# Transformer layer with attention, gated feed-forward and layer norms in split precision

A Trainium2 kernel in raw Bass, and a series of changes to it. Each change is traced through the code, then its result is given.

The kernel builds one instruction list per engine in a `Queue`. `put` appends an instruction and, unless `sig` is false, returns a token of semaphore and count, and `wait` turns tokens into `wait_ge`, so a wait can only name an instruction that has already been queued. A first phase normalizes eight tiles of 512 rows and projects them to queries, keys, values and gate columns; each fp32 operand is split into a high and a low part and multiplied in three matmuls. A second phase runs eight blocks of attention: scores in PSUM banks 0 to 3, the product with the values in banks 4 and 5, then row sums and the output projection. A third phase runs the feed-forward layer and the final normalization. SBUF buffers are placed by hand at fixed offsets and reuse each other's bytes, so the tokens and the offsets together keep them apart.

## The inputs

The reference program's inputs, by name, type and shape:

~~~text
L0_attn_x: float32 [2, 2048, 1024]
L0_attn_Wqkv: float32 [1024, 768]
L0_attn_bqkv: float32 [768]
L0_attn_Wo: float32 [256, 1024]
L0_attn_bo: float32 [1024]
L0_ffn_gate_w: float32 [1024, 8]
L0_ffn_up_w: float32 [1024, 2048]
L0_ffn_down_w: float32 [2048, 1024]
L0_ffn_fc1_w: float32 [1024, 512]
L0_ffn_fc2_w: float32 [512, 1024]
L0_ffn_expert_w: float32 [512, 512]
L0_ffn_ln_gamma: float32 [1024]
L0_ffn_ln_beta: float32 [1024]
~~~

## The kernel

This version passes the check below. Parts that the changes do not touch are left out, as marked.

~~~python
from contextlib import ExitStack
import numpy as np
import concourse.bass as bass
from concourse import mybir
from concourse.alu_op_type import AluOpType as ALU
F32 = mybir.dt.float32
F32R = mybir.dt.float32r
AF = mybir.ActivationFunctionType
AX = mybir.AxisListType.X
EPS = 1e-5
KB = 1024
BASE = 1152
class Queue:
    def __init__(self, sem):
        self.sem, self.count, self.ops, self.known = sem, 0, [], {}
    def wait(self, *toks):
        for sem, val in toks:
            if self.known.get(sem.name, 0) < val:
                self.known[sem.name] = val
                self.ops.append(lambda e, s=sem, v=val: e.wait_ge(s, v))
    def put(self, fn, *toks, sig=True):
        self.wait(*toks)
        if not sig:
            self.ops.append(fn)
            return None
        self.count += 1
        self.ops.append(lambda e: fn(e).then_inc(self.sem, 1))
        return (self.sem, self.count)
    def emit(self, e):
        for op in self.ops:
            op(e)
class Slot:
    def __init__(self, sem):
        self.sem, self.n = sem, 0
def transformer_layer(nc, x, wqk, wv, bqk, bv, wo, woT, bo, boc, gate, upfc, dn, expT, fc2, gamma, beta, out):
    ctx = ExitStack()
    sem = lambda name: ctx.enter_context(nc.semaphore(name))
    slab = ctx.enter_context(nc.sbuf_tensor("slab", [128, 229344 - BASE], mybir.dt.uint8))
    psum = ctx.enter_context(nc.psum_tensor("psum", [128, 4096], F32))
    def at(name, shape, dt, kb):
        return nc.alloc_sbuf_tensor_at(name, shape, dt, offset=BASE + int(kb * KB))
    def bank(b, n=512):
        return psum[:, 512 * b:512 * b + n]
    pe, act, dve, pool, sp = (Queue(sem(n)) for n in ("s_pe", "s_act", "s_dve", "s_pool", "s_sp"))
    slots = {}
    def slot(name):
        if name not in slots:
            slots[name] = Slot(sem("d_" + name))
        return slots[name]
    def dma(dst, src, sl, *toks):
        s = slot(sl)
        s.n += 16
        sp.wait(*toks)
        sp.ops.append(lambda e: e.dma_start(dst, src).then_inc(s.sem, 16))
        return (s.sem, s.n)
    def A(o, i, f, *toks, **kw):
        return act.put(lambda e: e.activation(o, i, f, **kw), *toks)
    def TT(o, a, b, op, *toks, q=None):
        return (q or dve).put(lambda e: e.tensor_tensor(o, a, b, op=op), *toks)
    def TS(o, a, s1, s2, op0, op1, *toks, q=None):
        return (q or dve).put(lambda e: e.tensor_scalar(o, a, s1, s2, op0=op0, op1=op1), *toks)
    def STT(o, a, s, b, op0, op1, *toks):
        return dve.put(lambda e: e.scalar_tensor_tensor(o, a, s, b, op0=op0, op1=op1), *toks)
    def CP(o, i, *toks):
        return dve.put(lambda e: e.tensor_copy(o, i), *toks)
    def mm(o, w, m, start, stop, *toks, sig=False, **kw):
        return pe.put(lambda e: e.matmul(o, w, m, start=start, stop=stop, **kw), *toks, sig=sig)
    def f(ap):
        return ap.bitcast(F32)
    class Plan:
        def __init__(self):
            self.at = {}
        def add(self, n, fn, *a):
            self.at.setdefault(n, []).append(lambda: fn(*a))
        def run(self, n):
            for fn in self.at.pop(n, ()):
                fn()
    qk_s = nc.dram_tensor("qk_s", (8, 4, 128, 512), F32).ap()
    v_s = nc.dram_tensor("v_s", (4096, 264), F32).ap()
    att_s = nc.dram_tensor("att_s", (4096, 1032), F32).ap()
    x1b_s = nc.dram_tensor("x1b_s", (4096, 1024), F32).ap()
    e2_s = nc.dram_tensor("e2_s", (2, 4, 128, 512), F32).ap()
    def perm(ap, t):
        return ap[512 * t:512 * t + 512].rearrange("(g t r) h -> t g r h", g=4, t=4)
    xP = [perm(x, t) for t in range(8)]
    attP = [perm(att_s, t) for t in range(8)]
    gxP = [perm(v_s, t) for t in range(8)]
    x1bP = [perm(x1b_s, t) for t in range(8)]
    outP = [perm(out, t) for t in range(8)]
    pos = [220 * KB + 736]
    def small(name, shape, dt=F32):
        t = nc.alloc_sbuf_tensor_at(name, shape, dt, offset=BASE + pos[0])
        pos[0] += (int(np.prod(shape[1:])) * 4 + 31) // 32 * 32
        assert BASE + pos[0] <= 229344
        return t
    idn = small("idn", [128, 128])
    bqs = small("bqs", [128, 4])
    pw = small("pw", [128, 4])
    st = small("st", [128, 4, 12])
    mvA, veA, rA, tA = (small(n, s) for n, s in (("mvA", [128, 4, 2]), ("veA", [128, 4]), ("rA", [128, 4]), ("tA", [128, 4])))
    mvZ, veZ, rZ, tZ = (small(n, s) for n, s in (("mvZ", [128, 4, 2]), ("veZ", [128, 4]), ("rZ", [128, 4]), ("tZ", [128, 4])))
    stz = small("stz", [128, 4, 12])
    m4 = small("m4", [128, 4])
    rinv = small("rinv", [128, 4])
    rsum = small("rsum", [128, 4])
    mx8 = small("mx8", [128, 8])
    lg = small("lg", [128, 8])
    s4 = small("s4", [128, 2, 4])
    GR = small("GR", [128, 8, 8])
    mv1 = small("mv1", [128, 32, 2])
    SG = small("SG", [128, 2, 8])
    GX = small("GX", [128, 8])
    ga, gc, gb = small("ga", [128, 8]), small("gc", [128, 8]), small("gb", [128, 1])
    one = small("one", [128, 1])
    def fill(t, v):
        return pool.put(lambda e: e.memset(t, v))
    def diag(t, base, n, *toks):
        return pool.put(lambda e: e.affine_select(
            out=t, in_=t, compare_op=ALU.not_equal, fill=1.0, base=base, pattern=[[-1, n]],
            channel_multiplier=1), *toks)
    t_i = fill(idn[:, :], 0.0)
    t_pw = fill(pw[:, :], -0.5)
    t_one = fill(one[:, :], 1.0)
    t_idn = diag(idn[:, :], 0, 128, t_i)
    def bn(src, dst, *toks):
        return dve.put(lambda e: e.bn_stats(dst, src), *toks)
    def aggr(mv, s, *toks):
        return dve.put(lambda e: e.bn_aggr(mv, s), *toks)
    def rstd(mv, ve, r, tm, a, b, *toks):
        V, R, T = ve[:, a:b], r[:, a:b], tm[:, a:b]
        k = TS(V, mv[:, a:b, 1], EPS, None, ALU.add, ALU.bypass, *toks, q=pool)
        k = TT(R, V, pw[:, a:b], ALU.pow, k, t_pw, q=pool)
        for _ in range(1):
            k = TT(T, R, R, ALU.mult, k, q=pool)
            k = TT(T, T, V, ALU.mult, k, q=pool)
            k = TS(T, T, -0.5, 1.5, ALU.mult, ALU.add, k, q=pool)
            k = TT(R, R, T, ALU.mult, k, q=pool)
        return k
    ETH, ETL = (at(n, [128, 4, 512], F32R, o) for n, o in (("ETH", 0), ("ETL", 8)))
# ... lines 140 to 142 left out
    ETR = at("ETR", [128, 4, 512], F32, 192.5)
    WQH, WQL = (at(n, [128, 4, 8, 128], F32R, o) for n, o in (("WQH", 64), ("WQL", 80)))
    WVH, WVL = (at(n, [128, 8, 264], F32R, o) for n, o in (("WVH", 96), ("WVL", 104.25)))
    WQR = at("WQR", [128, 4, 8, 128], F32, 144.5)
    WVR = at("WVR", [128, 8, 256], F32, 160.5)
    XA = [(at(f"XA{i}h", [128, 8, 512], F32R, 112.5 + 32 * i), at(f"XA{i}l", [128, 8, 512], F32R, 128.5 + 32 * i))
          for i in range(2)]
    RAW = at("RAW", [128, 4, 1024], F32, 176.5)
    T0 = at("T0", [128, 32, 4, 32], F32, 192.5)
    OUT = at("OUT", [128, 3, 512], F32, 208.5)
    bvb = at("bvb", [128, 264], F32, 214.5)
    STG = at("STG", [128, 2, 512], F32, 215.75)
    KH, KL = (at(n, [128, 2, 2048], F32R, o) for n, o in (("KH", 0), ("KL", 16)))
    VH, VL = (at(n, [128, 16, 256], F32R, o) for n, o in (("VH", 32), ("VL", 48)))
    QA = [(at(f"Q{i}h", [128, 2, 512], F32R, 112.5 + 8 * i), at(f"Q{i}l", [128, 2, 512], F32R, 116.5 + 8 * i))
          for i in range(2)]
    SA = at("SA", [128, 10, 1024], F32, 64)
    mx = at("mx", [128, 1024], F32, 176.6875)
    MB = at("MB", [128, 512], F32, 180.6875)
    ld_x = {}
    def load_x(t, tt, *toks):
        ld_x[t, tt] = dma(RAW[:, tt, :], xP[t][tt], f"raw{tt}", *toks)
    ld_e, ld_f = {}, {}
    def load_e(mt):
        ld_e[mt] = dma(ETR[:, mt, :], expT[:, mt, :], f"et{mt}")
    def load_f(mt, nh):
        ns = slice(512 * nh, 512 * nh + 512)
        ld_f[mt, nh] = dma(F2R[:, mt, ns], fc2[:, mt, ns], f"f2{mt}{nh}")
    for mt in range(2):
        load_e(mt)
        load_f(mt, 0)
    load_x(0, 0)
    load_e(2)
    load_f(2, 0)
    load_x(0, 1)
    load_e(3)
    load_f(3, 0)
    load_x(0, 2)
    load_x(0, 3)
    for mt in range(4):
        load_f(mt, 1)
    ld_bq = dma(bqs[:, :], bqk, "bq")
    ld_g = dma(GR[:, :, :], gate, "gr")
    t_bv0 = dve.put(lambda e: e.memset(bvb[:, 256:264], 0.0))
    ld_bv = dma(bvb[:, 0:256], bv.rearrange("(a n) -> a n", a=1).to_broadcast([128, 256]), "bv")
    ld_wq = [dma(WQR[:, i], wqk[i], f"wq{i}") for i in range(4)]
    ld_wv = dma(WVR[:, :, :], wv, "wv")
    def split(h, lo, src, *toks):
        a = A(h, src, AF.Copy, *toks)
        hi_tok[0] = a
        return TT(lo, src, f(h), ALU.subtract, a)
    hi_tok = {}
    dev_t = {}
    rs1, nrm1, tr1, sh1, xs1 = {}, {}, {}, {}, {}
    def ln_stats(t, tt):
        bn(RAW[:, tt, 0:512], st[:, tt, 0:6], ld_x[t, tt])
        k = bn(RAW[:, tt, 512:1024], st[:, tt, 6:12])
        rs1[t, tt] = aggr(mv1[:, 4 * t + tt, :], st[:, tt, :], k)
    def ln_rstd(t, a, b):
        k = rstd(mv1[:, 4 * t:4 * t + 4], veA, rA, tA, a, b, rs1[t, b - 1], *dev_t.values())
        dev_t[0] = TT(mv1[:, 4 * t + a:4 * t + b, 1], veA[:, a:b], rA[:, a:b], ALU.mult, k, q=pool)
        for tt in range(a, b):
            rs1[t, tt] = k
    def ln_norm(t, tt):
        nrm1[t, tt] = TS(RAW[:, tt, :], RAW[:, tt, :], mv1[:, 4 * t + tt, 0:1], rA[:, tt:tt + 1],
                         ALU.subtract, ALU.mult, rs1[t, tt])
    def ln_tr(t, tt, *free):
        tr1[t, tt] = dve.put(lambda e: e.transpose(
            T0[:, :, tt, :], RAW[:, tt, :].rearrange("p (j c) -> p j c", c=32)), nrm1[t, tt], *free)
    def shuffle(t0, dst, g, m, sl, *toks):
        src = t0[32 * g:32 * g + 32].rearrange("p (j m) t r -> p m j (t r)", m=4)[:, m]
        return dma(f(dst[32 * m:32 * m + 32, :, 128 * g:128 * g + 128]), src, sl, *toks)
    def ln_shuffle(t, n, *free):
        for m in range(4):
            sh1[t] = shuffle(T0, XA[t % 2][1], n, m, "shuf", tr1[t, 3], *free)
    def x_split(t, n):
        h, lo = XA[t % 2]
        xs1[t, n] = split(h[:, 2 * n:2 * n + 2, :], lo[:, 2 * n:2 * n + 2, :], f(lo[:, 2 * n:2 * n + 2, :]), sh1[t])
    e_sp, f_sp, wsp, hi_t = {}, {}, {}, {}
    def e_split(mt):
        e_sp[mt] = split(ETH[:, mt, :], ETL[:, mt, :], ETR[:, mt, :], ld_e[mt])
    def f_split(mt, nh):
        ns = slice(512 * nh, 512 * nh + 512)
        f_sp[mt, nh] = split(F2H[:, mt, ns], F2L[:, mt, ns], F2R[:, mt, ns], ld_f[mt, nh])
        hi_t[mt, nh] = hi_tok[0]
    def wq_split(i):
        wsp[i] = split(WQH[:, i], WQL[:, i], WQR[:, i], ld_wq[i])
    def wv_split(n):
        wsp[4] = split(WVH[:, 4 * n:4 * n + 4, 0:256], WVL[:, 4 * n:4 * n + 4, 0:256], WVR[:, 4 * n:4 * n + 4], ld_wv)
        if n == 1:
            wsp[4] = split(WVH[:, :, 256:264], WVL[:, :, 256:264], GR[:, :, :], ld_g)
    t_e2, ev_e2 = {}, {}
    def e2_mm(mt, nh):
        def parts(lt):
            return (bank(4 * nh + lt), ETH[:, mt, 128 * lt:128 * lt + 128], ETL[:, mt, 128 * lt:128 * lt + 128],
                    F2H[:, mt, 512 * nh:512 * nh + 512], F2L[:, mt, 512 * nh:512 * nh + 512])
        if mt == 0:
            for lt in range(4):
                o, eh, el, fh, fl = parts(lt)
                mm(o, eh, fh, True, False, hi_t[mt, nh])
        for lt in range(4):
            o, eh, el, fh, fl = parts(lt)
            if mt > 0:
                mm(o, eh, fh, False, False, e_sp[mt], f_sp[mt, nh])
            mm(o, eh, fl, False, False, f_sp[mt, nh])
            t_e2[nh, lt] = mm(o, el, fh, False, mt == 3, e_sp[mt], sig=(mt == 3))
    def e2_evac(nh, a, on_act):
        b0 = 4 * nh + 2 * a
        dst, src = E2O[nh][:, 2 * a:2 * a + 2, :], psum[:, 512 * b0:512 * b0 + 1024].rearrange("p (a n) -> p a n", a=2)
        toks = (t_e2[nh, 2 * a + 1],) + ((f_sp[3, 1],) if nh else ())
        t = A(dst, src, AF.Copy, *toks) if on_act else CP(dst, src, *toks)
        ev_e2[nh, a] = t
        for lt in (2 * a, 2 * a + 1):
            st_e2[nh] = dma(e2_s[nh, lt], E2O[nh][:, lt, :], f"e2{nh}", t)
    st_e2 = {}
    xt_pe, xt_ev = {}, {}
    def xt_tr(u, a):
        for c in range(2):
            k, b = 2 * a + c, 4 * u + 2 * (a % 2) + c
            for tt in range(4):
                o = bank(b).rearrange("p (g t r) -> p t g r", g=4, t=4)[:, tt]
                i = RAW[:, tt, 128 * k:128 * k + 128]
                prev = xt_ev[u, a - 2] if a >= 2 else ev_e2[u, a]
                xt_pe[u, a] = pe.put(lambda e, o=o, i=i: e.transpose(o, i, idn[:, :]), nrm1[u, tt], t_idn, prev,
                                  sig=(c == 1 and tt == 3))
    def xt_evac(u, a, *free):
        b = 4 * u + 2 * (a % 2)
        src = psum[:, 512 * b:512 * b + 1024].rearrange("p (a n) -> p a n", a=2)
        h, lo = XA[u]
        xs1[u, a] = split(h[:, 2 * a:2 * a + 2, :], lo[:, 2 * a:2 * a + 2, :], src, xt_pe[u, a], *free)
        xt_ev[u, a] = xs1[u, a]
# ... lines 274 to 331 left out
    def out_slot():
        s = out_n[0] % 3
        out_n[0] += 1
        return s
    def pe_qk(t, i, half):
        h, lo = XA[t % 2]
        for k in range(4 * half, 4 * half + 4):
            prev = ev_qk[t - 1, i] if t else xt_ev[0, 2 + i // 2]
            mm(bank(i), WQH[:, i, k, :], h[:, k, :], k == 0, False, wsp[i], xs1[t, k // 2], prev)
            mm(bank(i), WQH[:, i, k, :], lo[:, k, :], False, False)
            t_pqk[t, i] = mm(bank(i), WQL[:, i, k, :], h[:, k, :], False, k == 7, sig=(k == 7))
    def ev_qk_f(t, i):
        s = out_slot()
        ev_qk[t, i] = A(OUT[:, s, :], bank(i), AF.Identity, t_pqk[t, i], ld_bq, *out_tok.get(s, ()), bias=bqs[:, i:i + 1])
        out_at[t, i] = s
    def st_qk_f(t, i):
        s = out_at[t, i]
        st_qk[t, i] = dma(qk_s[t, i], OUT[:, s, :], f"out{s}", ev_qk[t, i])
        out_tok[s] = (st_qk[t, i],)
# ... lines 351 to 363 left out
    def ev_v_f(t, tt):
        s = out_slot()
        ev_v[t, tt] = TT(OUT[:, s, 0:264], bank(4 + tt, 264), bvb[:, :], ALU.add, t_pv[t, tt], ld_bv, t_bv0, *out_tok.get(s, ()))
        out_at[t, 4 + tt] = s
    def st_v_f(t, tt):
        s = out_at[t, 4 + tt]
        st_v[t, tt] = dma(v_s[512 * t + 128 * tt:512 * t + 128 * tt + 128], OUT[:, s, 0:264], f"out{s}", ev_v[t, tt])
        out_tok[s] = (st_v[t, tt],)
# ... lines 372 to 386 left out
    def kv_split(b, what, k, *free):
        s = stg[b, what, k]
        if what == "k":
            h, lo = KH[:, :, 256 * k:256 * k + 256], KL[:, :, 256 * k:256 * k + 256]
        else:
            h, lo = VH[:, 2 * k:2 * k + 2, :], VL[:, 2 * k:2 * k + 2, :]
        b2 = stg["bufs"][s].rearrange("p (a n) -> p a n", a=2)
        kv_sp[b, what, k] = split(h, lo, b2, kv_ld[b, what, k], *free)
        stg["free"][s] = (kv_sp[b, what, k],)
    kv_ld = {}
    q_sp, q_ld = {}, {}
    def q_load_a(i, d):
        s = d
        q_ld[i, d] = dma(stg["bufs"][s], qk_s[i, d], f"{stg['pre']}{s}", st_qk[i, d], *stg["free"].get(s, ()))
    def q_split_a(i, d):
        q_sp[i] = split(QA[i % 2][0][:, d, :], QA[i % 2][1][:, d, :], stg["bufs"][d], q_ld[i, d], t_pv[6, 3])
        stg["free"][d] = (q_sp[i],)
# ... lines 404 to 421 left out
    def sa(i, k):
        return (8 * i + k) % 10
    sa_free = {}
    def ev_S(i, k):
        s = sa(i, k)
        S_ev[i, k] = A(SA[:, s, :], psum[:, 1024 * (k % 2):1024 * (k % 2) + 1024], AF.Copy, S_pe[i, k], *sa_free.get(s, ()))
    def mx_op(i, k, *toks):
        s = SA[:, sa(i, k), :]
        if k == 0:
            mx_t[i, k] = CP(mx[:, :], s, S_ev[i, k], *toks)
        else:
            mx_t[i, k] = TT(mx[:, :], mx[:, :], s, ALU.max, S_ev[i, k], mx_t[i, k - 1])
    def m_fold(i):
        mxf[i] = TT(mx[:, 0:512], mx[:, 0:512], mx[:, 512:1024], ALU.max, mx_t[i, 7])
    m4_t = {}
    def m_tr(i):
        for j in range(4):
            o, s = bank(2)[:, 128 * j:128 * j + 128], mx[:, 128 * j:128 * j + 128]
            t = pe.put(lambda e, o=o, s=s: e.transpose(o, s, idn[:, :]), mxf[i], S_ev[i, 7], t_idn, sig=(j == 3))
        m4_t[i] = dve.put(lambda e: e.tensor_reduce(m4[:, :], bank(2).rearrange("p (a b) -> p a b", b=128), axis=AX, op=ALU.max), t)
    def m_bc(i, *free):
        for j in range(4):
            o, s = bank(3)[:, 128 * j:128 * j + 128], m4[:, j:j + 1].to_broadcast([128, 128])
            t = pe.put(lambda e, o=o, s=s: e.transpose(o, s, idn[:, :]), m4_t[i], sig=(j == 3))
        MB_t[i] = A(MB[:, :], bank(3), AF.Copy, t, *free)
    sub_t, exp_t, ph_t, pl_t, acc_t, pv_t = {}, {}, {}, {}, {}, {}
    def P_sub(i, k):
        s = SA[:, sa(i, k), :].rearrange("p (c n) -> p c n", c=2)
        mb = MB[:, :].rearrange("p (o n) -> p o n", o=1).to_broadcast([128, 2, 512])
        sub_t[i, k] = TT(s, s, mb, ALU.subtract, MB_t[i], S_ev[i, k])
    def P_exp(i, k):
        s = SA[:, sa(i, k), :]
        exp_t[i, k] = A(s, s, AF.Exp, sub_t[i, k], scale=1.0 / 16.0)
    plan = Plan()
    for t in range(8):
# ... lines 457 to 471 left out
    for u in range(2, 8):
# ... lines 473 to 477 left out
        for tt in range(4):
            plan.add(10 + tt // 2 if u == 2 else b + 4 + tt // 2, ln_norm, u, tt)
            plan.add(10 + tt // 2 if u == 2 else b + 6 + tt // 2,
                     lambda u=u, tt=tt: ln_tr(u, tt, *((sh1[u - 1],) if u > 2 else ())))
        for n in range(4):
            plan.add(12 * (u - 1) + n, lambda u=u, n=n: ln_shuffle(u, n, t_pv[u - 2, 3]))
            plan.add(12 * (u - 1) + 7 + n, x_split, u, n)
    todo = [(w, k) for k in range(8) for w in "kv"]
    for j, (w, k) in enumerate(todo):
        n = 12 * (4 + j // 6) + 5 + j % 6
        plan.add(n, kv_load, 0, w, k)
# ... lines 489 to 503 left out
            pe_v(t, n - 8)
        if g == 92:
            m_tr(0)
        if g == 93:
            m_bc(0)
            P_sub(0, 0)
        plan.run(g)
        if g == 94:
            P_exp(0, 0)
            P_sub(0, 1)
    plan.run(96)
    t_A = t_pv[7, 3]
    PP = [(at(f"PH{i}", [128, 2, 512], F32R, o), at(f"PL{i}", [128, 2, 512], F32R, o + 4)) for i, o in enumerate((128.5, 136.5, 104))]
    WOH, WOL = (at(n, [128, 2, 1032], F32R, o) for n, o in (("WOH", 144.5), ("WOL", 152.5625)))
    WOR = at("WOR", [128, 2, 1024], F32, 160.625)
    WOT = at("WOT", [128, 8, 256], F32, 168.625)
    OH, OL = (at(n, [128, 2, 512], F32R, o) for n, o in (("OH", 160.625), ("OL", 164.625)))
    ATT = at("ATT", [128, 2, 1032], F32, 168.625)
    acc = at("acc", [128, 1024], F32, 182.6875)
    QR = at("QR", [128, 2, 512], F32, 186.6875)
    KVR = at("KVR", [128, 2, 512], F32, 190.6875)
    LA = at("LA", [128, 1032], F32, 190.6875)
    BO = at("BO", [128, 1024], F32, 194.71875)
    LX = at("LX", [128, 1024], F32, 198.71875)
    gred, boc_s = at("gred", [128, 2, 8], F32, 200.71875), at("boc_s", [128, 8], F32, 200.875)
    GW, WGS = at("GW", [128, 8, 8], F32, 198.71875), at("WGS", [8, 256], F32, 199.71875)
    T2 = at("T2", [128, 32, 4, 32], F32, 204.71875)
    stg = {"n": 0, "free": {}, "bufs": [KVR[:, 0, :], KVR[:, 1, :]], "pre": "kvr"}
    ld_bo = dma(BO[:, :], bo.rearrange("(a n) -> a n", a=1).to_broadcast([128, 1024]), "bo", sh1[7])
    ld_wo = dma(WOR[:, :, :], wo, "wo", t_A)
    wo_sp = {}
    def wo_split(d):
        wo_sp[d] = split(WOH[:, d, 0:1024], WOL[:, d, 0:1024], WOR[:, d, :], ld_wo)
    ld_boc = dma(boc_s[:, :], boc, "boc", sh1[7])
    ld_wot = dma(WOT[:, :, :], woT, "wot", t_A)
    wg = {}
    def gate_sums():
        ge = GR[:, :, :].rearrange("p k e -> p e k")
        bc = boc_s[:, :].rearrange("p (k o) -> p k o", o=1).to_broadcast([128, 8, 8])
        a = TT(GW[:, :, :], GR[:, :, :], bc, ALU.mult, ld_g, ld_boc, sh1[7])
        dve.put(lambda e: e.tensor_reduce(gred[:, 0, :], ge, axis=AX, op=ALU.add))
        wg["a"] = dve.put(lambda e: e.tensor_reduce(gred[:, 1, :], GW[:, :, :].rearrange("p k e -> p e k"), axis=AX, op=ALU.add), a)
    def gate_sums2():
        k = mm(bank(7, 16), one[:, :].to_broadcast([128, 128]), gred[:, :, :].rearrange("p a e -> p (a e)"), True, True,
               wg["a"], t_one, ev_v[7, 3], sig=True)
        wg["sg"] = CP(SG[:, :, :].rearrange("p a e -> p (a e)"), bank(7, 16), k)
    def wo_gate1():
        for k in range(8):
            t = mm(bank(6)[0:8, 0:256], GR[:, k, :], WOT[:, k, :], k == 0, k == 7, ld_g, ld_wot, ev_v[7, 2], sig=(k == 7))
        wg[0] = A(WGS[:, :], bank(6)[0:8, 0:256], AF.Copy, t, sh1[7])
    def wo_gate2():
        for d in range(2):
            o, i = bank(6)[:, 256 + 8 * d:264 + 8 * d], WGS[:, 128 * d:128 * d + 128]
            t = pe.put(lambda e, o=o, i=i: e.transpose(o, i, idn[0:8, 0:8]), wg[0], sig=(d == 1))
        src = bank(6)[:, 256:272].rearrange("p (d e) -> p d e", d=2)
        wo_sp[1] = wg[1] = split(WOH[:, :, 1024:1032], WOL[:, :, 1024:1032], src, t)
    def q_load(i):
        q_ld[i] = dma(QR[:, :, :], qk_s[i, 0:2].rearrange("d p n -> p d n"), "qr", st_qk[i, 0], st_qk[i, 1],
                      q_sp[i - 1] if i > 2 else tr1[7, 3])
    def q_split(i):
        q_sp[i] = split(QA[i % 2][0][:, :, :], QA[i % 2][1][:, :, :], QR[:, :, :], q_ld[i], S_pe[i - 2, 7])
    def pslot(i, k):
        return PP[(8 * i + k) % 3]
    def pfree(i, k):
        n = 8 * i + k - 3
        return (pv_t[n // 8, n % 8],) if n >= 0 else (t_A,)
    def P_h(i, k):
        s = SA[:, sa(i, k), :].rearrange("p (c n) -> p c n", c=2)
        ph_t[i, k] = A(pslot(i, k)[0][:, :, :], s, AF.Copy, exp_t[i, k], *pfree(i, k))
    def P_l(i, k):
        s = SA[:, sa(i, k), :].rearrange("p (c n) -> p c n", c=2)
        h, lo = pslot(i, k)
        pl_t[i, k] = TT(lo[:, :, :], s, f(h[:, :, :]), ALU.subtract, ph_t[i, k], *pfree(i, k))
        sa_free[sa(i, k)] = (pl_t[i, k], ph_t[i, k])
    def P_acc(i, k):
        s = SA[:, sa(i, k), :]
        if k == 0:
            acc_t[i, k] = CP(acc[:, :], s, exp_t[i, k], *((rs_t[i - 1],) if i else (tr1[7, 3],)))
        else:
            acc_t[i, k] = TT(acc[:, :], acc[:, :], s, ALU.add, exp_t[i, k], acc_t[i, k - 1])
    def pe_PV(i, k):
        b = i // 4
        h, lo = pslot(i, k)
        for d in range(2):
            o = bank(4 + d)
            for c in range(2):
                kt = 2 * k + c
                toks = [pl_t[i, k], kv_sp[b, "v", k]]
                if k == 0 and i > 0:
                    toks += [att_ev[i - 1, 9]]
                if k == 0 and i == 0:
                    toks += [ev_v[7, 0], ev_v[7, 1]]
                ds = slice(128 * d, 128 * d + 128)
                mm(o, VH[:, kt, ds], h[:, c, :], k == 0 and c == 0, False, *toks)
                mm(o, VH[:, kt, ds], lo[:, c, :], False, False)
                last = d == 1 and c == 1
                pv_t[i, k] = mm(o, VL[:, kt, ds], h[:, c, :], False, k == 7 and c == 1, sig=last)
    oh_t = {}
    rs_t, o_t, rinv_t, accf, wo_pe, att_ev, att_st = {}, {}, {}, {}, {}, {}, {}
    def acc_fold(i):
        accf[i] = TT(acc[:, 0:512], acc[:, 0:512], acc[:, 512:1024], ALU.add, acc_t[i, 7])
    def row_sums(i):
        for tt in range(4):
            toks = [accf[i]]
            if i > 0:
                toks.append(att_ev[i - 1, 11])
            else:
                toks.append(wg["sg"])
            o, a = bank(7)[:, 128 * tt:128 * tt + 128], acc[:, 128 * tt:128 * tt + 128]
            rs_t[i] = pe.put(lambda e, o=o, a=a: e.transpose(o, a, idn[:, :]), *toks, sig=(tt == 3))
    def row_inv(i):
        k = dve.put(lambda e: e.tensor_reduce(rsum[:, :], bank(7).rearrange("p (a b) -> p a b", b=128), axis=AX, op=ALU.add), rs_t[i])
        rinv_t[i] = dve.put(lambda e: e.reciprocal(rinv[:, :], rsum[:, :]), k, *((att_ev[i - 1, 11],) if i else ()))
    def o_evac_h(i):
        src = psum[:, 2048:3072].rearrange("p (d n) -> p d n", d=2)
        toks = [pv_t[i, 7], *((wo_pe[i - 1, 11],) if i else (wo_sp[1], wo_sp[0]))]
        oh_t[i] = A(OH[:, :, :], src, AF.Copy, *toks)
    def o_evac_l(i):
        src = psum[:, 2048:3072].rearrange("p (d n) -> p d n", d=2)
        o_t[i] = TT(OL[:, :, :], src, f(OH[:, :, :]), ALU.subtract, oh_t[i])
    def pe_wo(i, g):
        tt, c = divmod(g, 3)
        o = bank(4 + g % 4, 344)
        ts_, ns = slice(128 * tt, 128 * tt + 128), slice(344 * c, 344 * c + 344)
        if g >= 4:
            prev = att_ev[i, g - 4]
        elif g == 3:
            prev = rinv_t[i]
        else:
            prev = att_ev[i - 1, 10] if i else wg[1]
        toks = [o_t[i], wo_sp[1], prev]
        for d in range(2):
            mm(o, OH[:, d, ts_], WOH[:, d, ns], d == 0, False, *toks)
            mm(o, OH[:, d, ts_], WOL[:, d, ns], False, False)
            wo_pe[i, g] = mm(o, OL[:, d, ts_], WOH[:, d, ns], False, d == 1, sig=(d == 1))
    def ev_wo(i, g):
        tt, c = divmod(g, 3)
        n = 4 * i + tt
        toks = [wo_pe[i, g], rinv_t[i]]
        if n >= 2:
            toks.append(att_st[(n - 2) // 4, (n - 2) % 4])
        att_ev[i, g] = A(ATT[:, n % 2, 344 * c:344 * c + 344], bank(4 + g % 4, 344), AF.Copy, *toks, scale=rinv[:, tt:tt + 1])
        if c == 2:
            r = 512 * i + 128 * tt
            att_st[i, tt] = dma(att_s[r:r + 128, :], ATT[:, n % 2, :], f"att{n % 2}", att_ev[i, g])
    XH, XL = at("XH", [128, 8, 512], F32R, 0), at("XL", [128, 8, 512], F32R, 16)
    def ln2_shuffle(t, g, m, *free):
        sh2[t] = shuffle(T2, XL, g, m, "shuf2", ln2_tr[t, 3], *free)
    def x2_split(t, n):
        xs2[t, n] = split(XH[:, 2 * n:2 * n + 2, :], XL[:, 2 * n:2 * n + 2, :], f(XL[:, 2 * n:2 * n + 2, :]), sh2[t])
    ln2_tr, sh2, x1b_st, xs2 = {}, {}, {}, {}
    gl_t, gm_t, s4_t = {}, {}, {}
    def ln2_tasks(t, tt, lx_free=(), la_free=tuple, t2_free=(), beta_now=False):
        s = {}
        def load():
            prev = 4 * t + tt - 1
            p = (prev // 4, prev % 4)
            s["x"] = dma(LX[:, :], xP[t][tt], "lx", *((ln2_tr[p],) if prev >= 0 else ()), *lx_free)
            s["a"] = dma(LA[:, :], attP[t][tt], "la", *(att_st[t, q] for q in range(4)),
                         *((x1b_st[p], gl_t[p]) if prev >= 0 else ()), *la_free())
            s["g"] = dma(GX[:, :], gxP[t][tt][:, :, 256:264], "gx", *(st_v[t, q] for q in range(4)),
                         *((gl_t[p],) if prev >= 0 else ()))
        def add1():
            s["k"] = TT(LX[:, :], LX[:, :], BO[:, :], ALU.add, s["x"], ld_bo)
        def add2():
            s["k"] = TT(LX[:, :], LX[:, :], LA[:, 0:1024], ALU.add, s["k"], s["a"])
            if beta_now:
                s["b"] = dma(LA[:, 0:1024], beta.rearrange("(a n) -> a n", a=1).to_broadcast([128, 1024]), "la", s["k"])
        def st1():
            bn(LX[:, 0:512], st[:, tt, 0:6], s["k"])
            s["st"] = bn(LX[:, 512:1024], st[:, tt, 6:12])
        def st2():
            k = aggr(mvA[:, tt, :], st[:, tt, :], s["st"])
            s["r"] = rstd(mvA, veA, rA, tA, tt, tt + 1, k, dev_t[0])
        def gate():
            k = TS(ga[:, :], GX[:, :], mv1[:, 4 * t + tt, 1:2], None, ALU.mult, ALU.bypass, s["g"], q=pool)
            k = TT(ga[:, :], ga[:, :], LA[:, 1024:1032], ALU.add, k, s["a"], q=pool)
            k2 = TT(gb[:, :], mv1[:, 4 * t + tt, 0:1], mvA[:, tt, 0:1], ALU.subtract, s["r"], q=pool)
            k2 = TS(gc[:, :], SG[:, 0, :], gb[:, :], None, ALU.mult, ALU.bypass, k2, wg["sg"], q=pool)
            k = TT(ga[:, :], ga[:, :], gc[:, :], ALU.add, k, k2, q=pool)
            k = TT(ga[:, :], ga[:, :], SG[:, 1, :], ALU.add, k, q=pool)
            prev = 4 * t + tt - 1
            k = TS(lg[:, :], ga[:, :], rA[:, tt:tt + 1], None, ALU.mult, ALU.bypass, k,
                   *((gm_t[prev],) if prev >= 0 else ()), q=pool)
            gl_t[t, tt] = k
        def top2():
            k = dve.put(lambda e: e.max(mx8[:, :], lg[:, :]), gl_t[t, tt])
            gm_t[4 * t + tt] = k
            s4_t[t] = TT(s4[:, t % 2, tt:tt + 1], mx8[:, 0:1], mx8[:, 1:2], ALU.add, k)
        def addb():
            if beta_now:
                s["w"] = TT(LA[:, 0:1024], LX[:, :], LA[:, 0:1024], ALU.add, s["b"], s["k"])
            else:
                s["w"] = TT(LA[:, 0:1024], LX[:, :], BETA[:, :], ALU.add, s["k"], ld_beta)
        def store():
            x1b_st[t, tt] = dma(x1bP[t][tt], LA[:, 0:1024], "la", s["w"])
        def norm():
            s["n"] = TS(LX[:, :], LX[:, :], mvA[:, tt, 0:1], rA[:, tt:tt + 1], ALU.subtract, ALU.mult, s["r"])
        def trans():
            ln2_tr[t, tt] = dve.put(lambda e: e.transpose(
                T2[:, :, tt, :], LX[:, :].rearrange("p (j c) -> p j c", c=32)), s["n"], *t2_free)
        return [load, add1, add2, st1, st2, gate, addb, norm, trans, top2, store]
    def P_exph(i, k):
        P_exp(i, k)
        P_h(i, k)
    def P_accl(i, k):
        P_acc(i, k)
        P_l(i, k)
    w_ld, w_sp, w_pe = {}, {}, {}
    WR = [(at(f"WH{n}", [128, 512], F32R, o), at(f"WL{n}", [128, 512], F32R, o + 2))
          for n, o in enumerate((112, 116, 120, 124, 80, 84))]
    WRAW = [at(f"WRAW{n}", [128, 512], F32, o) for n, o in enumerate((202.71875, 186.6875, 188.6875, 176.6875, 178.6875))]
    def chain(i, k):
        return (ph_t[i, k], pl_t[i, k], acc_t[i, k])
    def ring_free(c):
        r = c % 6
        if c >= 6:
            return (w_pe[c - 6],)
        if r < 4:
            return (S_pe[7, 7],)
        return chain(6, 6 + r - 4)
    def w_load(c):
        t, n = divmod(c, 80)
        if n < 40:
# ... lines 728 to 733 left out
        if c >= 5:
            toks += (w_sp[c - 5],)
        elif c < 3:
            toks += (q_sp[7], sh1[7])
        else:
            toks += (m4_t[7],)
        w_ld[c] = dma(WRAW[c % 5][:, :], src, f"w{c % 5}", *toks)
    def w_split(c):
        h, lo = WR[c % 6]
        w_sp[c] = split(h[:, :], lo[:, :], WRAW[c % 5][:, :], w_ld[c], *ring_free(c))
    done = [0, 0]
    def advance(c):
        while done[1] <= min(c + 5, 639):
            while done[0] <= min(done[1] + 4, 639):
                w_load(done[0])
                done[0] += 1
            w_split(done[1])
            done[1] += 1
    def w_first(n):
        w_load(n)
        done[0] += 1
    plan = Plan()
    plan.add(0, wo_split, 0)
    plan.add(15, lambda: stg["free"].update({0: (x1b_st[0, 0],), 1: (x1b_st[0, 0],)}))
    plan.add(1, wo_split, 1)
    plan.add(1, gate_sums)
    plan.add(3, gate_sums2)
    plan.add(4, wo_gate1)
    plan.add(5, wo_gate2)
    for i in range(2, 8):
        plan.add(8 * (i - 2) + 2, q_load, i)
        plan.add(8 * (i - 2) + 4, q_split, i)
    for k in range(8):
        plan.add(16 + k, kv_load, 1, "k", k)
        plan.add(18 + k, lambda k=k: kv_split(1, "k", k, S_pe[3, k]))
        plan.add(25 + k, kv_load, 1, "v", k)
        plan.add(27 + k, lambda k=k: kv_split(1, "v", k, pv_t[3, k]))
    for tt, b in enumerate((9, 34, 41, 48)):
        beside = ln2_tasks(0, tt, lx_free=(sh1[7],), la_free=lambda tt=tt: (kv_sp[0, "v", 7], sh1[7]) if tt == 0 else (kv_sp[1, "v", 7],),
                           t2_free=(*(st_v[7, c] for c in range(4)), *(st_qk[7, c] for c in range(4)), q_sp[1]),
                           beta_now=True)
        for n, task in zip((0, 1, 1, 2, 3, 3, 3, 4, 4, 4, 4), beside):
            plan.add(b + n, task)
# ... lines 777 to 780 left out
    def pv_step(i, k):
        pe_PV(i, k)
        if k + 2 < 8:
            P_exph(i, k + 2)
        if k + 3 < 8:
            P_sub(i, k + 3)
        if k + 2 < 8:
            P_accl(i, k + 2)
        if k == 6:
            acc_fold(i)
# ... lines 791 to 836 left out
                    mx_op(i + 2, 0)
            if i == 6:
                if g in (0, 2, 4):
                    advance(g // 2 - 5)
                if g >= 8:
                    x2_split(0, g - 8)
    HP = [(at(f"HH{p}", [128, 4, 2, 128], F32R, o), at(f"HL{p}", [128, 4, 2, 128], F32R, o + 4))
          for p, o in enumerate((92, 64, 72, 32, 40, 48, 56, 100, 128, 136))]
    RT = at("RT", [128, 4, 2, 128], F32, 88)
    GAMMA, BETA = at("GAMMA", [128, 1024], F32, 144), at("BETA", [128, 1024], F32, 148)
    SB = at("SB", [128, 4, 128], F32, 156)
    Z = at("Z", [128, 4, 1024], F32, 160.125)
    RES = [at("RES0", [128, 1024], F32, 108), at("RES1", [128, 1024], F32, 180.6875)]
    h_t, hp_free = {}, {}
    up_pe, up_ev, dn_pe, z_ev, fin = {}, {}, {}, {}, {}
    def set0(t):
        return 0 if t % 2 == 0 else 4
    def up_chunk(t, n, *extra):
        p, kq = divmod(n, 4)
        h, lo = WR[(80 * t + n) % 6]
        b0 = set0(t) + 2 * (p % 2)
        toks = [w_sp[80 * t + n], xs2[t, kq], *extra]
        if p >= 2:
            toks.append(up_ev[t, p - 2])
        elif t > 0:
            toks += [z_ev[t - 1, 0, (2 * (p % 2)) // 2]]
        for kk in range(2):
            k = 2 * kq + kk
            for c in range(2):
# ... lines 866 to 869 left out
                last = kk == 1 and c == 1
                w_pe[80 * t + n] = mm(o, lo[:, ws], XH[:, k, :], False, k == 7, sig=last)
        if kq == 3:
            up_pe[t, p] = w_pe[80 * t + n]
    def h_free(t, p):
        if t > 0:
            return (dn_pe[t - 1, 1, 2 * p + 1],)
        if p == 0:
            return chain(7, 1) + chain(7, 2)
        if p == 1:
            return chain(7, 4) + chain(7, 5)
        if p == 2:
            return chain(7, 6) + chain(7, 7)
        return chain(7, 3) + (pv_t[7, 7],)
    rt_free = {}
    def up_evac1(t, p):
# ... lines 886 to 893 left out
        else:
            a = A(dst, src, AF.Copy, up_pe[t, p], *free)
            up_ev[t, p] = a
            sb = SB[:, :, :].rearrange("p t (o n) -> p t o n", o=1).to_broadcast([128, 4, 2, 128])
            h_t[t, p] = TT(RT[:, :, :, :], RT[:, :, :, :], sb, ALU.mult, a, sb_t[t])
    def up_evac2(t, p):
        hh, hl = HP[p]
        h_t[t, p] = split(hh[:, :, :, :], hl[:, :, :, :], RT[:, :, :, :], h_t[t, p], *h_free(t, p))
        rt_free[0] = (h_t[t, p],)
    def dn_tile(t, n, tt, last):
# ... lines 904 to 910 left out
        if j == 0:
            if nh == 0:
                toks += [sb_t[t]] + ([z_ev[t - 1, 1, tt // 2]] if t > 0 else [att_ev[7, 10], att_ev[7, 11], o_t[7]])
            else:
                toks += [up_ev[t, 8 + tt // 2]]
        mm(o, hh[:, tt, j % 2, :], h[:, :], j == 0, False, *toks)
        mm(o, hh[:, tt, j % 2, :], lo[:, :], False, False)
        w_pe[c] = mm(o, hl[:, tt, j % 2, :], h[:, :], False, j == 19, sig=last)
    def dn_chunk(t, n):
        for tt in range(4):
            dn_tile(t, n, tt, last=(tt == 3))
        dn_pe[t, (n - 40) // 20, (n - 40) % 20] = w_pe[80 * t + n]
    z_free = {}
    def z_evac(t, nh, hf):
        b0 = (4 - set0(t)) if nh == 0 else set0(t)
        src = psum[:, 512 * (b0 + 2 * hf):512 * (b0 + 2 * hf) + 1024].rearrange("p (a n) -> p a n", a=2)
        z_ev[t, nh, hf] = A(Z[:, 2 * hf:2 * hf + 2, 512 * nh:512 * nh + 512], src, AF.Copy, dn_pe[t, nh, 19],
                            *z_free.get(2 * hf, ()), *z_free.get(2 * hf + 1, ()))
    bz = {}
    def z_stat(t, nh, tt):
        bz[t, nh, tt] = bn(Z[:, tt, 512 * nh:512 * nh + 512], stz[:, tt, 6 * nh:6 * nh + 6], z_ev[t, nh, tt // 2],
                           *((bz[t, 0, tt],) if nh else ()))
    res_ld, res_free, ag_t = {}, {}, {}
    def res_load(t, tt):
        s = tt % 2
        res_ld[t, tt] = dma(RES[s][:, :], x1bP[t][tt], f"res{s}", x1b_st[t, tt], *res_free.get(s, (att_ev[7, 11], rs_t[7], sub_t[7, 7])))
    def z_fin(t, a, b):
        for tt in range(a, b):
            k = ag_t[t, tt] = aggr(mvZ[:, tt, :], stz[:, tt, :], bz[t, 1, tt])
        k = rstd(mvZ, veZ, rZ, tZ, a, b, k)
        for tt in range(a, b):
            fin[t, tt] = k
    def z_out1(t, tt):
        z = Z[:, tt, :]
        out1[t, tt] = STT(z, z, mvZ[:, tt, 0:1], GAMMA[:, :], ALU.subtract, ALU.mult, ag_t[t, tt], ld_gamma)
    out1 = {}
    def z_out2(t, tt):
        z = Z[:, tt, :]
        fin[t, tt] = STT(z, z, rZ[:, tt:tt + 1], RES[tt % 2][:, :], ALU.mult, ALU.add, fin[t, tt], out1[t, tt], res_ld[t, tt])
        res_free[tt % 2] = (fin[t, tt],)
    def z_store(t, tt):
        fin[t, tt] = dma(outP[t][tt], Z[:, tt, :], f"zo{tt}", fin[t, tt])
        z_free[tt] = (fin[t, tt],)
    sb_t = {}
    def gate_bc(t):
        b = 6 - set0(t)
        for tt in range(4):
            o, s = bank(b)[:, 128 * tt:128 * tt + 128], s4[:, t % 2, tt:tt + 1].to_broadcast([128, 128])
            k = pe.put(lambda e, o=o, s=s: e.transpose(o, s, idn[:, :]), s4_t[t],
                       *((z_ev[t - 1, 1, 0], z_ev[t - 1, 1, 1]) if t else (o_t[7], att_ev[7, 10], att_ev[7, 11], rinv_t[7])),
                       sig=(tt == 3))
        sb_t[t] = A(SB[:, :, :].rearrange("p t n -> p (t n)"), bank(b), AF.Copy, k, *((h_t[t - 1, 9],) if t else ()))
# ... lines 963 to 1060 left out
        def _(e):
            sp.emit(e)
        @block.tensor
        def _(e):
            pe.emit(e)
        @block.scalar
        def _(e):
            act.emit(e)
        @block.vector
        def _(e):
            dve.emit(e)
        @block.gpsimd
        def _(e):
            pool.emit(e)
    ctx.close()
def kernel(**inputs):
# ... lines 1077 to 1081 left out
    W = a["L0_attn_Wqkv"]
# ... lines 1083 to 1103 left out
    for name, v in ins.items():
        v = _np.ascontiguousarray(v)
        arrays[f"in_{name}_dram"] = v
        args.append(nc.dram_tensor(f"in_{name}_dram", v.shape, _mybir.dt.from_np(v.dtype), kind="ExternalInput").ap())
    args.append(nc.dram_tensor("out_0_dram", (4096, 1024), _mybir.dt.float32, kind="ExternalOutput").ap())
# ... lines 1109 to 1112 left out
~~~

## The check

Each version is built for the chip and then run in the instruction-level simulator with its race detector on. The run must end, and the outputs must be finite and agree with the reference within bounds. A version can fail by a data race (a PSUM bank conflict among them), a semaphore race, a deadlock, NaN or inf, wrong values, a read of memory that it has not written, or a refusal by the build. The simulator fills memory that was never written with NaN and refuses most reads of bytes that still belong to an earlier tile.

## Change 1, to the kernel above

This one passes the check and is taken as given; some later changes start from it.

~~~diff
--- before.py
+++ after.py
@@ -590,7 +590,7 @@
                 kt = 2 * k + c
                 toks = [pl_t[i, k], kv_sp[b, "v", k]]
                 if k == 0 and i > 0:
-                    toks += [att_ev[i - 1, 9]]
+                    toks += [o_t[i - 1]]
                 if k == 0 and i == 0:
                     toks += [ev_v[7, 0], ev_v[7, 1]]
                 ds = slice(128 * d, 128 * d + 128)
@@ -623,11 +623,11 @@
         o_t[i] = TT(OL[:, :, :], src, f(OH[:, :, :]), ALU.subtract, oh_t[i])
     def pe_wo(i, g):
         tt, c = divmod(g, 3)
-        o = bank(4 + g % 4, 344)
+        o = bank(6 + g % 2, 344)
         ts_, ns = slice(128 * tt, 128 * tt + 128), slice(344 * c, 344 * c + 344)
-        if g >= 4:
-            prev = att_ev[i, g - 4]
-        elif g == 3:
+        if g >= 2:
+            prev = att_ev[i, g - 2]
+        elif g == 1:
             prev = rinv_t[i]
         else:
             prev = att_ev[i - 1, 10] if i else wg[1]
@@ -642,7 +642,7 @@
         toks = [wo_pe[i, g], rinv_t[i]]
         if n >= 2:
             toks.append(att_st[(n - 2) // 4, (n - 2) % 4])
-        att_ev[i, g] = A(ATT[:, n % 2, 344 * c:344 * c + 344], bank(4 + g % 4, 344), AF.Copy, *toks, scale=rinv[:, tt:tt + 1])
+        att_ev[i, g] = A(ATT[:, n % 2, 344 * c:344 * c + 344], bank(6 + g % 2, 344), AF.Copy, *toks, scale=rinv[:, tt:tt + 1])
         if c == 2:
             r = 512 * i + 128 * tt
             att_st[i, tt] = dma(att_s[r:r + 128, :], ATT[:, n % 2, :], f"att{n % 2}", att_ev[i, g])
~~~

## Change 2, on top of change 1

~~~diff
--- before.py
+++ after.py
@@ -87,7 +87,7 @@
     gxP = [perm(v_s, t) for t in range(8)]
     x1bP = [perm(x1b_s, t) for t in range(8)]
     outP = [perm(out, t) for t in range(8)]
-    pos = [220 * KB + 736]
+    pos = [220 * KB + 256]
     def small(name, shape, dt=F32):
         t = nc.alloc_sbuf_tensor_at(name, shape, dt, offset=BASE + pos[0])
         pos[0] += (int(np.prod(shape[1:])) * 4 + 31) // 32 * 32
@@ -542,10 +542,9 @@
         bc = boc_s[:, :].rearrange("p (k o) -> p k o", o=1).to_broadcast([128, 8, 8])
         a = TT(GW[:, :, :], GR[:, :, :], bc, ALU.mult, ld_g, ld_boc, sh1[7])
         dve.put(lambda e: e.tensor_reduce(gred[:, 0, :], ge, axis=AX, op=ALU.add))
-        wg["a"] = dve.put(lambda e: e.tensor_reduce(gred[:, 1, :], GW[:, :, :].rearrange("p k e -> p e k"), axis=AX, op=ALU.add), a)
-    def gate_sums2():
+        a = dve.put(lambda e: e.tensor_reduce(gred[:, 1, :], GW[:, :, :].rearrange("p k e -> p e k"), axis=AX, op=ALU.add), a)
         k = mm(bank(7, 16), one[:, :].to_broadcast([128, 128]), gred[:, :, :].rearrange("p a e -> p (a e)"), True, True,
-               wg["a"], t_one, ev_v[7, 3], sig=True)
+               a, t_one, ev_v[7, 3], sig=True)
         wg["sg"] = CP(SG[:, :, :].rearrange("p a e -> p (a e)"), bank(7, 16), k)
     def wo_gate1():
         for k in range(8):
@@ -757,9 +756,8 @@
     plan.add(15, lambda: stg["free"].update({0: (x1b_st[0, 0],), 1: (x1b_st[0, 0],)}))
     plan.add(1, wo_split, 1)
     plan.add(1, gate_sums)
-    plan.add(3, gate_sums2)
-    plan.add(4, wo_gate1)
-    plan.add(5, wo_gate2)
+    plan.add(2, wo_gate1)
+    plan.add(3, wo_gate2)
     for i in range(2, 8):
         plan.add(8 * (i - 2) + 2, q_load, i)
         plan.add(8 * (i - 2) + 4, q_split, i)
~~~

The change starts the `small` tensors 480 bytes lower, folds `gate_sums2` into `gate_sums`, and plans `wo_gate1` and `wo_gate2` two steps earlier. Two things are to be checked: whether the `CP` into `SG` can wait on the bank 7 matmul without PE and DVE blocking each other, and whether the lowered `small` tensors, `idn` first, are disjoint from every live buffer below, `T2` included.

`gate_sums` puts the multiply and two reductions on VectorE, then the bank 7 matmul on PE, then the `CP` on VectorE. The matmul waits for `a`, `t_one` and `ev_v[7, 3]`, all returned by instructions queued before the `CP`, and PE work ahead of it was built from tokens already returned. No wait on PE up to this matmul points at VectorE work behind the `CP`, so the engines do not block each other.

`T2` starts at 204.71875 KB and holds 32 · 4 · 32 floats, 16,384 bytes, so it ends at 220 KB + 736. `idn` now starts at 220 KB + 256. The last 480 bytes of `T2`, floats 3976 to 4095, are columns 0 to 119 of `idn`. `trans` for `tt` 0 writes floats 3968 to 3999 at row 31, which replaces columns 0 to 23.

The printed code fills `idn` once, at the start, up to `t_idn`. `gate_bc(0)` transposes with `idn[:, :]` after `s4_t[0]`, which `top2` returns behind `trans` on VectorE. It reads bytes that belong to `T2`; on a chip the identity would hold normalized activations.

Verdict: it reads memory that it has not written, or goes out of bounds.

Result: the version read memory that it had not written, or went out of bounds.

~~~text
RuntimeError: Attempt to read data for sbuf tensor idn_49 (id: 7) accessed memory that's potentially conflicting with
  - T2_133 (line 41, 
~~~

## Change 3, on top of change 1

~~~diff
--- before.py
+++ after.py
@@ -542,10 +542,9 @@
         bc = boc_s[:, :].rearrange("p (k o) -> p k o", o=1).to_broadcast([128, 8, 8])
         a = TT(GW[:, :, :], GR[:, :, :], bc, ALU.mult, ld_g, ld_boc, sh1[7])
         dve.put(lambda e: e.tensor_reduce(gred[:, 0, :], ge, axis=AX, op=ALU.add))
-        wg["a"] = dve.put(lambda e: e.tensor_reduce(gred[:, 1, :], GW[:, :, :].rearrange("p k e -> p e k"), axis=AX, op=ALU.add), a)
-    def gate_sums2():
+        a = dve.put(lambda e: e.tensor_reduce(gred[:, 1, :], GW[:, :, :].rearrange("p k e -> p e k"), axis=AX, op=ALU.add), a)
         k = mm(bank(7, 16), one[:, :].to_broadcast([128, 128]), gred[:, :, :].rearrange("p a e -> p (a e)"), True, True,
-               wg["a"], t_one, ev_v[7, 3], sig=True)
+               a, t_one, ev_v[7, 3], sig=True)
         wg["sg"] = CP(SG[:, :, :].rearrange("p a e -> p (a e)"), bank(7, 16), k)
     def wo_gate1():
         for k in range(8):
@@ -757,9 +756,8 @@
     plan.add(15, lambda: stg["free"].update({0: (x1b_st[0, 0],), 1: (x1b_st[0, 0],)}))
     plan.add(1, wo_split, 1)
     plan.add(1, gate_sums)
-    plan.add(3, gate_sums2)
-    plan.add(4, wo_gate1)
-    plan.add(5, wo_gate2)
+    plan.add(2, wo_gate1)
+    plan.add(3, wo_gate2)
     for i in range(2, 8):
         plan.add(8 * (i - 2) + 2, q_load, i)
         plan.add(8 * (i - 2) + 4, q_split, i)
~~~

The change folds `gate_sums2` into `gate_sums`, so reductions, matmul and copy into `SG` are queued at step 1, and plans `wo_gate1` and `wo_gate2` at steps 2 and 3. Two things are to be checked: whether the `CP` into `SG` waits on a matmul that PE can reach without later DVE work, and whether `wo_gate1` and `wo_gate2` still have their inputs and bank 6 ordered by tokens.

`gate_sums` queues the multiply and two reductions on VectorE, then the matmul on PE, then the `CP` on VectorE. The matmul waits for `a`, the second reduction. VectorE's queue is strict FIFO according to the Trainium skill's page "PSUM — Partial Sum Buffer", so that count includes the reduction into `gred[:, 0, :]`. `ev_v[7, 3]` covers the last read of bank 7. Every token PE waits for up to this matmul was returned before the `CP` was queued, so PE reaches it without VectorE work behind the `CP`.

`wo_gate1` waits for `ld_g`, `ld_wot` and `ev_v[7, 2]`, the last reader of bank 6. The copy to `WGS` waits for the final matmul, and the transposes in `wo_gate2` wait for that copy, `wg[0]`. The split of columns 256 to 271 returns `wg[1]`, which `pe_wo(0, 0)` takes as `prev`. It writes `WOH` and `WOL` columns 1024 to 1031, apart from `wo_split`'s 0 to 1023. `wg["sg"]`, `wg[1]` and `wo_sp[1]` are set at earlier steps than in the version it starts from, so later lookups find them.

Verdict: it passes the check.

Result: the version passed the check.

## Change 4, on top of change 3

~~~diff
--- before.py
+++ after.py
@@ -87,7 +87,7 @@
     gxP = [perm(v_s, t) for t in range(8)]
     x1bP = [perm(x1b_s, t) for t in range(8)]
     outP = [perm(out, t) for t in range(8)]
-    pos = [220 * KB + 736]
+    pos = [220 * KB + 256]
     def small(name, shape, dt=F32):
         t = nc.alloc_sbuf_tensor_at(name, shape, dt, offset=BASE + pos[0])
         pos[0] += (int(np.prod(shape[1:])) * 4 + 31) // 32 * 32
@@ -109,6 +109,8 @@
     GR = small("GR", [128, 8, 8])
     mv1 = small("mv1", [128, 32, 2])
     SG = small("SG", [128, 2, 8])
+    gred = small("gred", [128, 2, 8])
+    boc_s = small("boc_s", [128, 8])
     GX = small("GX", [128, 8])
     ga, gc, gb = small("ga", [128, 8]), small("gc", [128, 8]), small("gb", [128, 1])
     one = small("one", [128, 1])
@@ -154,11 +156,11 @@
     STG = at("STG", [128, 2, 512], F32, 215.75)
     KH, KL = (at(n, [128, 2, 2048], F32R, o) for n, o in (("KH", 0), ("KL", 16)))
     VH, VL = (at(n, [128, 16, 256], F32R, o) for n, o in (("VH", 32), ("VL", 48)))
-    QA = [(at(f"Q{i}h", [128, 2, 512], F32R, 112.5 + 8 * i), at(f"Q{i}l", [128, 2, 512], F32R, 116.5 + 8 * i))
+    QA = [(at(f"Q{i}h", [128, 2, 512], F32R, 112 + 8 * i), at(f"Q{i}l", [128, 2, 512], F32R, 116 + 8 * i))
           for i in range(2)]
     SA = at("SA", [128, 10, 1024], F32, 64)
-    mx = at("mx", [128, 1024], F32, 176.6875)
-    MB = at("MB", [128, 512], F32, 180.6875)
+    mx = at("mx", [128, 1024], F32, 176.1875)
+    MB = at("MB", [128, 512], F32, 180.1875)
     ld_x = {}
     def load_x(t, tt, *toks):
         ld_x[t, tt] = dma(RAW[:, tt, :], xP[t][tt], f"raw{tt}", *toks)
@@ -183,6 +185,7 @@
         load_f(mt, 1)
     ld_bq = dma(bqs[:, :], bqk, "bq")
     ld_g = dma(GR[:, :, :], gate, "gr")
+    ld_boc = dma(boc_s[:, :], boc, "boc")
     t_bv0 = dve.put(lambda e: e.memset(bvb[:, 256:264], 0.0))
     ld_bv = dma(bvb[:, 0:256], bv.rearrange("(a n) -> a n", a=1).to_broadcast([128, 256]), "bv")
     ld_wq = [dma(WQR[:, i], wqk[i], f"wq{i}") for i in range(4)]
@@ -513,28 +516,26 @@
             P_sub(0, 1)
     plan.run(96)
     t_A = t_pv[7, 3]
-    PP = [(at(f"PH{i}", [128, 2, 512], F32R, o), at(f"PL{i}", [128, 2, 512], F32R, o + 4)) for i, o in enumerate((128.5, 136.5, 104))]
-    WOH, WOL = (at(n, [128, 2, 1032], F32R, o) for n, o in (("WOH", 144.5), ("WOL", 152.5625)))
-    WOR = at("WOR", [128, 2, 1024], F32, 160.625)
-    WOT = at("WOT", [128, 8, 256], F32, 168.625)
-    OH, OL = (at(n, [128, 2, 512], F32R, o) for n, o in (("OH", 160.625), ("OL", 164.625)))
-    ATT = at("ATT", [128, 2, 1032], F32, 168.625)
-    acc = at("acc", [128, 1024], F32, 182.6875)
-    QR = at("QR", [128, 2, 512], F32, 186.6875)
-    KVR = at("KVR", [128, 2, 512], F32, 190.6875)
-    LA = at("LA", [128, 1032], F32, 190.6875)
-    BO = at("BO", [128, 1024], F32, 194.71875)
-    LX = at("LX", [128, 1024], F32, 198.71875)
-    gred, boc_s = at("gred", [128, 2, 8], F32, 200.71875), at("boc_s", [128, 8], F32, 200.875)
-    GW, WGS = at("GW", [128, 8, 8], F32, 198.71875), at("WGS", [8, 256], F32, 199.71875)
-    T2 = at("T2", [128, 32, 4, 32], F32, 204.71875)
+    PP = [(at(f"PH{i}", [128, 2, 512], F32R, o), at(f"PL{i}", [128, 2, 512], F32R, o + 4)) for i, o in enumerate((128, 136, 104))]
+    WOH, WOL = (at(n, [128, 2, 1032], F32R, o) for n, o in (("WOH", 144), ("WOL", 152.0625)))
+    WOR = at("WOR", [128, 2, 1024], F32, 160.125)
+    WOT = at("WOT", [128, 8, 256], F32, 168.125)
+    OH, OL = (at(n, [128, 2, 512], F32R, o) for n, o in (("OH", 160.125), ("OL", 164.125)))
+    ATT = at("ATT", [128, 2, 1032], F32, 168.125)
+    acc = at("acc", [128, 1024], F32, 182.1875)
+    QR = at("QR", [128, 2, 512], F32, 186.1875)
+    KVR = at("KVR", [128, 2, 512], F32, 190.1875)
+    LA = at("LA", [128, 1032], F32, 190.1875)
+    BO = at("BO", [128, 1024], F32, 194.21875)
+    LX = at("LX", [128, 1024], F32, 198.21875)
+    GW, WGS = at("GW", [128, 8, 8], F32, 198.21875), at("WGS", [8, 256], F32, 199.21875)
+    T2 = at("T2", [128, 32, 4, 32], F32, 204.21875)
     stg = {"n": 0, "free": {}, "bufs": [KVR[:, 0, :], KVR[:, 1, :]], "pre": "kvr"}
     ld_bo = dma(BO[:, :], bo.rearrange("(a n) -> a n", a=1).to_broadcast([128, 1024]), "bo", sh1[7])
     ld_wo = dma(WOR[:, :, :], wo, "wo", t_A)
     wo_sp = {}
     def wo_split(d):
         wo_sp[d] = split(WOH[:, d, 0:1024], WOL[:, d, 0:1024], WOR[:, d, :], ld_wo)
-    ld_boc = dma(boc_s[:, :], boc, "boc", sh1[7])
     ld_wot = dma(WOT[:, :, :], woT, "wot", t_A)
     wg = {}
     def gate_sums():
@@ -711,7 +712,7 @@
     w_ld, w_sp, w_pe = {}, {}, {}
     WR = [(at(f"WH{n}", [128, 512], F32R, o), at(f"WL{n}", [128, 512], F32R, o + 2))
           for n, o in enumerate((112, 116, 120, 124, 80, 84))]
-    WRAW = [at(f"WRAW{n}", [128, 512], F32, o) for n, o in enumerate((202.71875, 186.6875, 188.6875, 176.6875, 178.6875))]
+    WRAW = [at(f"WRAW{n}", [128, 512], F32, o) for n, o in enumerate((202.21875, 186.1875, 188.1875, 176.1875, 178.1875))]
     def chain(i, k):
         return (ph_t[i, k], pl_t[i, k], acc_t[i, k])
     def ring_free(c):
@@ -844,7 +845,7 @@
     GAMMA, BETA = at("GAMMA", [128, 1024], F32, 144), at("BETA", [128, 1024], F32, 148)
     SB = at("SB", [128, 4, 128], F32, 156)
     Z = at("Z", [128, 4, 1024], F32, 160.125)
-    RES = [at("RES0", [128, 1024], F32, 108), at("RES1", [128, 1024], F32, 180.6875)]
+    RES = [at("RES0", [128, 1024], F32, 108), at("RES1", [128, 1024], F32, 180.1875)]
     h_t, hp_free = {}, {}
     up_pe, up_ev, dn_pe, z_ev, fin = {}, {}, {}, {}, {}
     def set0(t):
~~~

The change moves `gred` and `boc_s` into the lowered `small` region, loads `boc_s` early, and shifts `QA`, `mx`, `MB` and most later buffers down by half a kilobyte. Two things are to be checked: whether `mx` is first written only after the last read of any `XA[1]` bytes it covers, and whether `q_split_a` writes `QA` only after the last read of any `WVL` bytes it covers.

The low half of `XA[1]` spans 160.5 to 176.5 KB and `mx` now starts at 176.1875 KB, so its first 320 bytes are columns 432 to 511 of chunk 7. `ld_wo` waits for `t_A`, `t_pv[7, 3]`, before writing into that half. `m_tr(0)` at step 92 waits for `mxf[0]`, so every `mx_op(0, k)` has run before `pe_v(7, 3)` at step 95 needs those columns. That is one fault.

`WVL` takes 8 · 264 · 4 = 8,448 bytes from 104.25 KB, to 112.5 KB. `Q0h` now starts at 112 KB, so `q_split_a(0, 0)` overwrites `WVL[:, 7, 136:264]`. It waits for `t_pv[6, 3]`, yet tile 7's 264 columns need `WVL` too; `pfree` holds `PP[2]`, at 104 KB, until `t_A`.

`m_tr(0)` also waits for `S_ev[0, 7]`, scores made from `QA[0]`. The Trainium skill's page "TensorE: Matmul & The Clock Gate" keeps matmuls in program order, so `pe_v(7, 1)` at step 93 reads `WVL` after `Q0h` replaced its tail. This is met at least two steps before `pe_v(7, 3)`.

Verdict: it reads memory that it has not written, or goes out of bounds.

Result: the version read memory that it had not written, or went out of bounds.

~~~text
RuntimeError: Attempt to read data for sbuf tensor WVL_89 (id: 47) accessed memory that's potentially conflicting with
  - Q0h_105 (line 41, 
~~~
